# A change to a kernel

A Trainium2 kernel in raw Bass. Each change is traced through the code before it is run; then its result is given, and at the end why.

## The inputs

From the reference program:

~~~python
kernel_name = 'mk_hybrid_d1_jaxref_r8_6d8276'
~~~

The reference program's inputs, by name, type and shape:

~~~text
L0_attn_a_x: float32 [4, 1024, 256]
L0_attn_a_W_rvk: float32 [768, 256]
L0_attn_a_W_out: float32 [256, 256]
L0_attn_a_time_decay: float32 [256]
L0_attn_a_time_first: float32 [256]
L0_attn_b_wq: float32 [256, 256]
L0_attn_b_bq: float32 [256]
L0_attn_b_wk: float32 [256, 256]
L0_attn_b_bk: float32 [256]
L0_attn_b_wv: float32 [256, 256]
L0_attn_b_bv: float32 [256]
L0_attn_b_wg: float32 [256, 256]
L0_attn_b_bg: float32 [256]
L0_attn_b_wo: float32 [256, 256]
L0_attn_b_bo: float32 [256]
L0_attn_b_gn_w: float32 [256]
L0_attn_b_gn_b: float32 [256]
L0_attn_b_gamma: float32 [16]
L0_ffn_router_w: float32 [256, 64]
L0_ffn_router_bias: float32 [64]
L0_ffn_wg: float32 [64, 256, 64]
L0_ffn_wu: float32 [64, 256, 64]
L0_ffn_wd: float32 [64, 64, 256]
L0_ffn_swg: float32 [2, 256, 256]
L0_ffn_swu: float32 [2, 256, 256]
L0_ffn_swd: float32 [2, 256, 256]
~~~

## The kernel

This version passes the check below. Parts that the changes do not touch are left out, as marked.

~~~python
from contextlib import ExitStack
import concourse.bass as bass
from concourse import mybir
P = 128
F32 = mybir.dt.float32
BF16 = mybir.dt.bfloat16
I32 = mybir.dt.int32
U32 = mybir.dt.uint32
ALU = mybir.AluOpType
ACT = mybir.ActivationFunctionType
AX_X = mybir.AxisListType.X
EPS = 1e-5
class Arena:
    def __init__(self, tensor, floats):
        self.tensor, self.floats, self.at = tensor, floats, 0
# ... lines 16 to 42 left out
class Chain:
    def __init__(self, engine, sem, per_turn=0, turn=0, before=0):
        self.engine, self.sem, self.n = engine, sem, 0
        self.base = per_turn * turn + before
# ... lines 47 to 49 left out
    def settled(self):
        self.engine.wait_ge(self.sem, self.base + self.n)
# ... lines 52 to 58 left out
def time_mix(nc, k, x, w_rvk, w_out, time_decay, time_first):
    B, T, C = x.shape
    TB = T // P
    CH = C // P
    N = 512
    BLK = N // P
    HALVES = B * T // N
# ... lines 66 to 69 left out
    arena = k.arena
    arena.at = 0
# ... lines 72 to 75 left out
    first = arena.take(CH)
# ... lines 77 to 80 left out
    moments = arena.take(HALVES, BLK, 2)
    rstd = arena.take(HALVES, BLK)
    offset = arena.take(HALVES, BLK)
    xn = arena.take(2, BLK, C)
    xnt = arena.take(2, CH, N)
# ... lines 86 to 100 left out
    def place(n):
        return n // (2 * CH), n // CH % 2, n % CH
    with ExitStack() as ctx:
        sem = Sems(nc, ctx, "mix")
        rkv = [[ctx.enter_context(nc.psum_tensor(f"mix_{g}{c}", [P, N], F32)) for g in "kvr"] for c in range(2)]
        banks = [ctx.enter_context(nc.psum_tensor(f"mix_{g}", [P, N], F32)) for g in ("tp", "op")]
# ... lines 107 to 129 left out
        def _(act):
# ... lines 131 to 138 left out
            def copy_transposes(g):
                for c in range(CH):
                    act.wait_ge(sem("tp_full"), CH * g + c + 1)
                    act.activation(xnt[:, g % 2, c, :], banks[c][:, :], ACT.Copy).then_inc(sem("tp_read"), 1)
# ... lines 143 to 172 left out
            def normalise(g):
# ... lines 174 to 176 left out
                for j in range(BLK):
                    act.activation(xn[:, g % 2, j, :], k.res[:, BLK * g + j, :], ACT.Identity,
                                   bias=offset[:, g, j:j + 1], scale=rstd[:, g, j:j + 1]).then_inc(sem("xn_ready"), 1)
# ... lines 180 to 195 left out
        def _(pe):
            pe.wait_ge(k.const_ready, k.CONSTS)
            def transposes(g):
                for c in range(CH):
                    if g:
                        pe.wait_ge(sem("tp_read"), CH * (g - 1) + c + 1)
                    if g >= 4:
                        pe.wait_ge(sem("op_read"), CH * (g - 4) + c + 1)
                    for j in range(BLK):
                        if c == 0:
                            pe.wait_ge(sem("xn_ready"), BLK * g + j + 1)
                        last = pe.transpose(banks[c][:, j * P:(j + 1) * P], xn[:, g % 2, j, c * P:(c + 1) * P], k.ident[:, :])
                    last.then_inc(sem("tp_full"), 1)
# ... lines 209 to 220 left out
            def output(g):
                pe.wait_ge(sem("y_ready"), CH * (g + 1))
                for i, bank in enumerate(banks):
                    pe.wait_ge(sem("tp_read"), CH * min(g + 3, HALVES - 1) + i + 1)
                    if g:
                        pe.wait_ge(sem("op_read"), CH * (g - 1) + i + 1)
                    for j in range(2):
                        at = (2 * i + j) * P
                        for half in range(CH):
                            last = pe.matmul(bank[:, j * C:(j + 1) * C], yt[:, g % 2, half, at:at + P], wout[:, half, :],
                                             start=half == 0, stop=half == CH - 1)
                    last.then_inc(sem("op_full"), 1)
# ... lines 233 to 245 left out
        def _(pool):
# ... lines 247 to 249 left out
            def power(g):
                pool.wait_ge(sem("var_ready"), g + 1)
                steps.link(pool.tensor_tensor(rstd[:, g], rstd[:, g], k.minus_half[:, 0:BLK], ALU.pow))
                pool.tensor_tensor(offset[:, g], offset[:, g], rstd[:, g], ALU.mult).then_inc(sem("rstd_ready"), 1)
# ... lines 254 to 261 left out
        def _(dve):
# ... lines 263 to 269 left out
            steps = Chain(dve, sem("steps"))
# ... lines 271 to 278 left out
            def statistics(g):
                dve.wait_ge(sem(f"x{g}"), 16)
                for j in range(BLK):
                    steps.step(dve.bn_stats(stats[:, g, j, :], k.res[:, BLK * g + j, :]))
                steps.settled()
                for j in range(BLK):
                    steps.step(dve.bn_aggr(moments[:, g, j, :], stats[:, g, j, :]))
                steps.settled()
                steps.step(dve.tensor_scalar(rstd[:, g], moments[:, g, :, 1], EPS, None, ALU.add))
                steps.link(dve.tensor_scalar(offset[:, g], moments[:, g, :, 0], -1.0, None, ALU.mult))
                dve.sem_inc(sem("var_ready"), 1)
# ... lines 290 to 306 left out
                dve.wait_ge(sem("steps"), steps.n - 1)
# ... lines 308 to 340 left out
class Slots:
    TAIL = 8
    NOWHERE = 32768
# ... lines 344 to 351 left out
class Choices:
    def __init__(self, k, sem, ring, transfers, first=0):
        self.k, self.sem, self.ring, self.transfers, self.first = k, sem, ring, transfers, first
        self.G, self.K = ring.shape[1], ring.shape[2]
# ... lines 356 to 358 left out
    def gather(self, pool, t, apart=False):
        self.free(pool, t)
        for i in range(self.K):
            before = self.K * (t - self.first) + i - 2
            if apart and before >= 0:
                turn, place = divmod(before // self.K, self.G)
                pool.wait_ge(self.sem(f"in{(self.first + place) % self.G}_{i % 2}"),
# ... lines 366 to 376 left out
    def add_part(self, dve, pair, turn, place, i):
        k = self.k
        for j in range(2):
            if i == 0:
                for parity in range(min(self.transfers, 2)):
                    transfers = self.transfers // 2 if self.transfers > 1 else 1
                    dve.wait_ge(self.sem(f"in{place + j}_{parity}"), 16 * transfers * turn + 16 * transfers)
# ... lines 384 to 389 left out
    def add_tile(self, dve, t, turn, place):
        k = self.k
        tile = one_tile(k.res, t)
        for i in range(self.K):
            if i == 0:
                for parity in range(2):
                    dve.wait_ge(self.sem(f"in{place}_{parity}"), 16 * (self.K // 2) * (turn + 1))
# ... lines 397 to 403 left out
def experts(nc, k, phase, turn, scatters, early, sum_tiles, router_w, router_bias, w_gu, w_d, sw_gu, sw_d, out=None, first=None):
    NT, D = k.res.shape[1], k.res.shape[2]
    E = router_w.shape[1]
    F = w_d.shape[1]
    K = 4
    KH = D // P
    BLK = 4
    N = BLK * P
    NB = NT // BLK
    SH = sw_d.shape[0] // P
    NX = k.slots.tiles
    slots = k.slots
# ... lines 416 to 418 left out
    W = x_slots.shape[1]
    arena = k.arena
    arena.at = 0
    TRING, LRING, HRING = 4, 3, SH + 2
    xn = arena.take(NT, W)
# ... lines 424 to 428 left out
    place = arena.take(BLK, E)
    newer = arena.take(BLK, E)
# ... lines 431 to 434 left out
    xnt = [arena.take(KH, N)]
    assert arena.at <= E * D
    wd = arena.take(E, D, at=0)
    arena.at = E * D
# ... lines 439 to 442 left out
    rstd = arena.take(NB, BLK)
    offset = arena.take(NB, BLK)
# ... lines 445 to 468 left out
    moments = arena.take(NB, BLK, 2)
    best = arena.take(BLK, 8)
    which = arena.take(BLK, 8).bitcast(U32)
# ... lines 472 to 476 left out
    arena.at = at_experts
# ... lines 478 to 491 left out
    elif out is None:
        assert arena.at <= arena.floats
    G = 8
    if sum_tiles:
        arena.at = 0
        chosen_y = arena.take(G, K, D)
        late_sgu = arena.take(KH, 2 * SH * P)
        late_sd = arena.take(SH, D)
        late_xn = arena.take(max(len(FFN_LATER), 1), BLK, D)
        late_xnt = arena.take(2, KH * N).rearrange("p r (h n) -> p r h n", n=N)
        GRING, LATE_HRING = 3, 2 * SH
        late_sg = arena.take(GRING, N)
        late_sht = arena.take(LATE_HRING, N)
        assert arena.at <= E * D + 2 * KH * E * F
# ... lines 506 to 513 stand in the diff
    LANDED = 16 * BLK * K
    WD_LOADS = NB + 2
    assert 1 <= FB < NB - AHEAD + 2
    with ExitStack() as ctx:
        sem = Sems(nc, ctx, phase)
# ... lines 519 to 523 left out
        ranks = narrow[3][:, :].rearrange("p (j e) -> p j e", e=E)
        gate_ps = [wide[i][:, 0, :] for i in range(2)]
        up_ps = [wide[i][:, 1, :] for i in range(2)]
# ... lines 527 to 533 stand in the diff
                sp.wait_ge(sem(f"landed{n}"), LANDED)
        handed = {"slots": sem("slots_handed"), "y": sem("y_handed")}
        def hand_over(engine, what):
# ... lines 537 to 540 left out
        def route_sync(sp):
# ... lines 542 to 549 left out
            for n in range(NB):
                if n == NB - 2:
# ... lines 552 to 555 left out
                    sp.dma_start(expert_row[0:1], slots.expert.rearrange("(o n) -> o n", o=1)).then_inc(sem("expert_in"), 16)
# ... lines 557 to 561 left out
                if n < NB - 1:
                    wait_landed(sp, n)
                    if n < DONE:
                        sp.wait_ge(sem("tp_full"), KH * (turn_of[n] + 1))
# ... lines 566 to 569 left out
        def route_tensor(pe):
            def transposes(n, h):
                pe.wait_ge(sem("xn_done"), BLK * (n + 1))
                if turn_of[n]:
                    pe.wait_ge(sem("tp_read"), KH * turn_of[n] + h)
                for j in range(BLK):
                    last = pe.transpose(tp_of(n, h)[:, j * P:(j + 1) * P], xn[:, BLK * n + j, h * P:(h + 1) * P],
                                        k.ident[:, :])
                last.then_inc(sem("tp_full"), 1)
            def logits(n):
                pe.wait_ge(sem("tp_read"), KH * (turn_of[n] + 1))
                if n:
                    pe.wait_ge(sem("lg_copied"), n)
                for j in range(BLK):
                    for h in range(KH):
                        last = pe.matmul(lg[:, j, :], xnt[n % TRING][:, h, j * P:(j + 1) * P], rw[:, h, :],
                                         start=h == 0, stop=h == KH - 1)
                last.then_inc(sem("lg_full"), 1)
            def rank(n):
                pe.wait_ge(sem("chosen_ready"), n + 1)
                if n:
                    pe.wait_ge(sem("ranks_read"), n)
                pe.matmul(ranks[:, 0:BLK, :], k.tri_bf[:, :], chosen[:, :], start=True, stop=False, skip_group_check=True)
                for back in range(1, BLK):
                    pe.matmul(ranks[:, back:BLK, :], k.ones_bf[:, :], chosen[:, 0:(BLK - back) * E],
                              start=False, stop=back == BLK - 1, skip_group_check=True)
                for j in range(BLK):
                    last = pe.matmul(ranks[:, BLK, :], k.ones_bf[:, :], chosen[:, j * E:(j + 1) * E],
                                     start=j == 0, stop=j == BLK - 1, skip_group_check=True)
                last.then_inc(sem("ranked"), 1)
            def gate_up(n, j):
                q = SH * n + j
                pe.wait_ge(sem("tp_read"), KH * (turn_of[n] + 1))
# ... lines 603 to 620 left out
            if first:
                pe.sem_inc(sem("lg_full"), DONE)
                pe.sem_inc(sem("ranked"), DONE)
# ... lines 624 to 669 left out
            pe.wait_ge(sem("tp_full"), KH * NB)
# ... lines 671 to 675 left out
        def route_scalar(act):
# ... lines 677 to 683 left out
            def keep_transposes(n, h):
                act.wait_ge(sem("tp_full"), KH * turn_of[n] + h + 1)
                if n >= TRING:
                    if n - TRING < FB:
                        act.wait_ge(sem("gu_full"), SH * (n - TRING + 1))
                    act.wait_ge(sem("lg_full"), n - TRING + 1)
                act.activation(xnt[n % TRING][:, h, :], tp_of(n, h)[:, :], ACT.Copy).then_inc(sem("tp_read"), 1)
            def keep_logits(n):
                act.wait_ge(sem("lg_biased"), n + 1)
                if n >= LRING:
                    act.wait_ge(sem("picks_done"), n - LRING + 1)
                act.activation(logit[n % LRING], lg[:, :, :], ACT.Copy).then_inc(sem("lg_copied"), 1)
# ... lines 696 to 701 left out
            if first:
                act.sem_inc(sem("xn_done"), BLK * DONE)
                act.sem_inc(sem("lg_copied"), DONE)
                normalise(2)
                for n in (2, 0, 1):
                    keep_transposes(n, 0)
# ... lines 708 to 713 stand in the diff
                normalise(0, 2)
                keep_transposes(0, 0)
                keep_transposes(0, 1)
                normalise(1)
                keep_logits(0)
                keep_transposes(1, 0)
                keep_transposes(1, 1)
                normalise(2)
                keep_transposes(2, 0)
                keep_transposes(2, 1)
                keep_logits(1)
                silu(0, 0)
                normalise(3)
                keep_logits(2)
# ... lines 728 to 748 left out
            act.wait_ge(sem("tp_read"), KH * NB)
# ... lines 750 to 752 left out
            hand_over(act, "slots")
        def route_gpsimd(pool):
            pool.iota(tile_no[0:NX // 2], [[P, 2]], base=0, channel_multiplier=2 * P,
                      allow_small_or_imprecise_dtypes=True).then_inc(sem("tables"), 1)
            powers = Chain(pool, sem("power_steps"))
            def power(first, end):
                pool.wait_ge(sem("var_ready"), end)
                powers.link(pool.tensor_tensor(rstd[:, first:end], rstd[:, first:end],
                                               k.minus_half[:, 0:BLK * (end - first)].rearrange("p (n j) -> p n j", j=BLK),
                                               ALU.pow))
# ... lines 763 to 788 stand in the diff
                                                out_offset=bass.IndirectOffsetOnAxis(ap=slot[:, t, i:i + 1], axis=0))\
                            .then_inc(sem(f"landed{n}"), 16)
                if n == DONE and first:
                    power(SEEN + 2, NB)
                if n == 1 and not first:
                    power(5, NB)
            pool.wait_ge(sem("moments_ready"), NB)
            hand_over(pool, "slots")
        def route_vector(dve):
            steps = Chain(dve, sem("steps"))
            def statistics(n):
                for j in range(BLK):
                    steps.step(dve.bn_stats(stats[:, j, :], k.res[:, BLK * n + j, :]))
                steps.settled()
                for j in range(BLK):
                    steps.step(dve.bn_aggr(moments[:, n, j], stats[:, j, :]))
                steps.settled()
                steps.step(dve.tensor_scalar(rstd[:, n], moments[:, n, :, 1], EPS, None, ALU.add))
                steps.link(dve.tensor_scalar(offset[:, n], moments[:, n, :, 0], -1.0, None, ALU.mult))
                dve.sem_inc(sem("var_ready"), 1)
# ... lines 809 to 837 left out
            def slots_of(n):
# ... lines 839 to 885 left out
            def pick_gates(n):
                by_choice = hot[n % LRING].rearrange("p (t i) e -> p t i e", i=K)
                dve.wait_ge(sem("lg_copied"), n + 1)
                steps.link(dve.tensor_tensor(picked.rearrange("p (t i) e -> p t i e", i=K), by_choice,
                                             logit[n % LRING].unsqueeze(2).to_broadcast([P, BLK, K, E]), ALU.mult))
                steps.link(dve.tensor_reduce(gate[:, BLK * n:BLK * (n + 1), :].rearrange("p t i -> p (t i)"), picked,
                                             AX_X, ALU.add))
                dve.sem_inc(sem("picks_done"), 1)
# ... lines 894 to 904 left out
            def name_pages():
# ... lines 906 to 908 left out
                dve.wait_ge(sem("tables"), 1)
# ... lines 910 to 915 left out
            if first:
                dve.sem_inc(sem("var_ready"), SEEN)
                dve.sem_inc(sem("lg_biased"), DONE)
                dve.sem_inc(sem("ranks_read"), DONE)
# ... lines 920 to 933 stand in the diff
                normalise_first(2)
                for n in range(2, 5):
                    statistics(n)
                choose(0)
                slots_of(0)
                statistics(5)
                choose(1)
                slots_of(1)
                multiply(0, 0)
                choose(2)
                pick_gates(0)
                multiply(0, 1)
                slots_of(2)
                pick_gates(1)
                statistics(6)
# ... lines 949 to 999 left out
        def experts_sync(sp):
# ... lines 1001 to 1009 left out
            sp.wait_ge(sem(f"landed{NB - 1}"), LANDED)
# ... lines 1011 to 1032 left out
            def transposes(n):
                pe.wait_ge(exp_sem(f"x_in{n % XRING}"), 16 * (n // XRING + 1))
                if n >= 2:
                    pe.wait_ge(exp_sem("xt_read"), n - 1)
                for j in range(2):
                    for h in range(KH):
                        last = pe.transpose(xt_ps[n % 2][:, (j * KH + h) * P:(j * KH + h + 1) * P],
                                            xin[:, n % XRING, j, h * P:(h + 1) * P], k.ident[:, :])
                last.then_inc(exp_sem("xt_full"), 1)
# ... lines 1042 to 1210 left out
        choices = Choices(k, sum_sem, chosen_y, 1) if sum_tiles else None
# ... lines 1212 to 1228 left out
        def sum_tensor(pe):
            def transposes(m, h):
                pe.wait_ge(sum_sem("xn_done"), m + 1)
                if m or h:
                    pe.wait_ge(sum_sem("tp_read"), KH * m + h)
                for j in range(BLK):
                    last = pe.transpose(tp[:, j * P:(j + 1) * P], late_xn[:, m, j, h * P:(h + 1) * P], k.ident[:, :])
                last.then_inc(sum_sem("tp_full"), 1)
            def gate_up(q):
                m, j = q // SH, q % SH
                pe.wait_ge(sum_sem("tp_read"), KH * (m + 1))
# ... lines 1240 to 1276 left out
        def sum_scalar(act):
# ... lines 1278 to 1285 left out
            def keep_transposes(m, h):
                act.wait_ge(sum_sem("tp_full"), KH * m + h + 1)
                if m >= 2:
                    act.wait_ge(sum_sem("gu_full"), SH * (m - 1))
                act.activation(late_xnt[:, m % 2, h, :], tp[:, :], ACT.Copy).then_inc(sum_sem("tp_read"), 1)
# ... lines 1291 to 1366 left out
        def _(dve):
            route_vector(dve)
            experts_vector(dve)
# ... lines 1370 to 1376 stand in the diff
        self.landed = k.first_landed
        self.D = k.res.shape[2]
        self.BLK, self.K, self.E = 4, k.gate.shape[2], experts
        BLK, K, E, R = self.BLK, self.K, self.E, self.ROUTED
        KH, NB = self.D // P, k.res.shape[1] // BLK
        W = self.D + k.slots.TAIL
        here = arena.at
        arena.at = arena.floats - (NB + 8) * E - 192
        self.TOP = arena.at
        self.ends = arena.take(NB, E)
        self.count = arena.take(2, E)
        self.rows = arena.take(2, E).bitcast(I32)
        self.place_of = arena.take(E)
# ... lines 1390 to 1406 stand in the diff
        self.chosen = [arena.take(BLK * E // 2).bitcast(BF16) for _ in range(R)]
        self.slot_f = arena.take(BLK * K)
        self.row = arena.take(BLK * K).bitcast(I32)
        self.within = arena.take(BLK * K).bitcast(I32)
        self.odd = arena.take(BLK * K).bitcast(I32)
        self.over = arena.take(E).bitcast(I32)
# ... lines 1413 to 1420 stand in the diff
        arena.at = here
    def load(self, sp):
# ... lines 1423 to 1425 left out
    def statistics(self, dve, steps, n):
        for j in range(self.BLK):
            steps.step(dve.bn_stats(self.stats[:, j, :], self.k.res[:, self.BLK * n + j, :]))
        steps.settled()
        for j in range(self.BLK):
            steps.step(dve.bn_aggr(self.moments[:, n, j], self.stats[:, j, :]))
        steps.settled()
        steps.step(dve.tensor_scalar(self.rstd[:, n], self.moments[:, n, :, 1], EPS, None, ALU.add))
        steps.link(dve.tensor_scalar(self.offset[:, n], self.moments[:, n, :, 0], -1.0, None, ALU.mult))
        dve.sem_inc(self.sem("first_var"), 1)
    def power(self, pool, powers, first, end):
        pool.wait_ge(self.sem("first_var"), end)
        here = self.rstd[:, first:end]
        powers.link(pool.tensor_tensor(here, here, self.k.minus_half[:, 0:self.BLK * (end - first)]
                                       .rearrange("p (n j) -> p n j", j=self.BLK), ALU.pow))
        pool.tensor_tensor(self.offset[:, first:end], self.offset[:, first:end], here, ALU.mult)\
            .then_inc(self.sem("first_rstd"), end - first)
    def normalise(self, act, t):
        n, j = t // self.BLK, t % self.BLK
        act.wait_ge(self.sem("first_rstd"), n + 1)
        act.activation(self.xn[:, t, 0:self.D], self.k.res[:, t, :], ACT.Identity, bias=self.offset[:, n, j:j + 1],
                       scale=self.rstd[:, n, j:j + 1]).then_inc(self.sem("first_xn"), 1)
# ... lines 1448 to 1455 stand in the diff
            last.then_inc(self.sem("first_tp"), 1)
    def keep_transposes(self, act, n, banks):
        for h, bank in enumerate(banks):
            act.wait_ge(self.sem("first_tp"), 2 * n + h + 1)
            act.activation(self.xnt[n][:, h, :], bank[:, :], ACT.Copy).then_inc(self.sem("first_xnt"), 1)
    def logits_of(self, bank, n):
        at = n * self.BLK * self.E
        return bank[:, at:at + self.BLK * self.E].rearrange("p (j e) -> p j e", e=self.E)
    def logits(self, pe, n, bank):
        pe.wait_ge(self.sem("first_w"), 32)
        pe.wait_ge(self.sem("first_xnt"), 2 * self.ROUTED)
        lg = self.logits_of(bank, n)
        for j in range(self.BLK):
            for h in range(2):
                last = pe.matmul(lg[:, j, :], self.xnt[n][:, h, j * P:(j + 1) * P], self.rw[:, h, :],
                                 start=h == 0, stop=h == 1)
        last.then_inc(self.sem("first_lg"), 1)
    def keep_logits(self, act, bank):
        act.wait_ge(self.sem("first_lg"), self.ROUTED)
        act.activation(self.logit.rearrange("p n j e -> p (n j e)"), bank[:, 0:self.ROUTED * self.BLK * self.E], ACT.Copy)\
            .then_inc(self.sem("first_logit"), 1)
    def choose(self, dve, steps, n):
        BLK, K, E = self.BLK, self.K, self.E
# ... lines 1479 to 1498 left out
    def rank(self, pe, n, bank):
        BLK, E = self.BLK, self.E
# ... lines 1501 to 1503 left out
        if n:
            pe.wait_ge(self.sem("first_read"), n)
# ... lines 1506 to 1513 left out
    def pick_gates(self, dve, steps, n):
        BLK, K, E = self.BLK, self.K, self.E
        steps.link(dve.tensor_tensor(self.picked.rearrange("p (t i) e -> p t i e", i=K),
                                     self.hot[n].rearrange("p (t i) e -> p t i e", i=K),
                                     self.logit[:, n].unsqueeze(2).to_broadcast([P, BLK, K, E]), ALU.mult))
        steps.link(dve.tensor_reduce(self.k.gate[:, BLK * n:BLK * (n + 1), :].rearrange("p t i -> p (t i)"), self.picked,
                                     AX_X, ALU.add))
    def places(self, dve, steps, n, bank):
        BLK, K, E = self.BLK, self.K, self.E
# ... lines 1523 to 1525 left out
        place, count, rows, ends, shift = self.place, self.count, self.rows, self.ends, self.shift
# ... lines 1527 to 1533 left out
        dve.sem_inc(self.sem("first_read"), 1)
# ... lines 1535 to 1549 left out
    def slots_of(self, dve, steps, n):
        BLK, K, E = self.BLK, self.K, self.E
        now = n % 2
        steps.link(dve.tensor_tensor(self.picked.rearrange("p (t i) e -> p t i e", i=K),
                                     self.hot[n].rearrange("p (t i) e -> p t i e", i=K),
                                     self.place.unsqueeze(2).to_broadcast([P, BLK, K, E]), ALU.mult))
# ... lines 1556 to 1562 left out
        dve.sem_inc(self.sem("first_slots"), 1)
# ... lines 1564 to 1566 left out
        steps.step(dve.tensor_tensor(self.place_of, self.count[:, now], self.shift, ALU.add))
        steps.link(dve.tensor_tensor(self.rows_of, self.rows[:, now], self.shift, ALU.add))
    def number_pairs(self, pool):
# ... lines 1570 to 1583 stand in the diff
def retention(nc, k, w_qk, w_vg, w_o, b_q, b_k, b_vg, b_o, gn_w, gn_b, gamma, sw_gu, sw_d, router_w, router_bias, batches):
    B = batches
    NT, D = k.res.shape[1], k.res.shape[2]
    TB = NT // B
    HEADS = gamma.shape[0]
    DH = D // HEADS
    CH = D // P
    HC = HEADS // CH
    GR = 4
    BLK = 4
    N = BLK * P
    T = TB * P
    H = TB // BLK
    COUNT = float(T * DH)
    assert DH * 2 * GR == P and H == 2 and CH == 2
    arena = k.arena
    arena.at = 0
    G = TB
# ... lines 1602 to 1616 left out
    moments = arena.take(BLK, 2)
    rstd = arena.take(BLK)
    offset = arena.take(BLK)
    xn = arena.take(TB, D)
    xnt = arena.take(H, CH, N)
# ... lines 1622 to 1631 left out
    update = arena.take(CH, P)
# ... lines 1633 to 1638 left out
    W = 3 * P + 1
# ... lines 1640 to 1649 left out
    first = FirstBlocks(k, router_w.shape[1], router_w, router_bias, masked_at + GR * 4 * P)
# ... lines 1651 to 1665 left out
    with ExitStack() as ctx:
        sem = Sems(nc, ctx, "ret")
        first.sem = sem
        choices = Choices(k, sem, chosen_y, k.gate.shape[2])
# ... lines 1670 to 1673 left out
        sc = [bank(f"sc{g}") for g in range(GR)]
# ... lines 1675 to 1685 left out
        PJ_T = 3 * CH
# ... lines 1687 to 1699 left out
        def _(sp):
# ... lines 1701 to 1732 left out
            sp.wait_ge(sem("added"), 2 * choices.K * (TB // 2 * (B - 1) + BLK // 2))
            first.load(sp)
        @block.tensor
        def _(pe):
# ... lines 1737 to 1790 left out
            def chunks(b):
                def output_of(j):
# ... lines 1793 to 1795 left out
                    pe.wait_ge(sem("masked_ready"), GR * (TB * b + j + 1))
# ... lines 1797 to 1813 left out
                for j in range(TB):
# ... lines 1815 to 1820 left out
                    for c in range(CH):
                        for g in range(GR):
                            if c == 0:
                                pe.wait_ge(sem("sc_read"), GR * (TB * b + j) + g + 1)
# ... lines 1825 to 1844 left out
            def output(b, last_one=False):
                for i in range(TB // 2):
                    pe.wait_ge(sem("rt_read"), RT_TURN * b + TB + 2 + max(i, 1))
                    if i == 0 and not last_one:
                        pe.wait_ge(sem("gated"), CH * (b + 1))
                    if i % (BLK // 2) == 0 and last_one:
                        pe.wait_ge(sem("gated"), CH * (b + 1 + i // (BLK // 2)))
                    for j in range(2):
                        for c in range(CH):
                            at = (2 * i + j) * P
                            last = pe.matmul(outs[i % 2][:, j * D:(j + 1) * D], ret[:, c, at:at + P], wo[:, c, :],
                                             start=c == 0, stop=c == CH - 1)
                    last.then_inc(sem("rt_full"), 1)
# ... lines 1858 to 1885 left out
            for g in range(GR):
                pe.matmul(sc[g][:, :], reverse, turned[:, g].rearrange("p c q n -> p (c q n)"), start=True, stop=True)\
                    .then_inc(sem("decay_turned"), 1)
            for b in range(B - 1):
                ending = b == B - 2
                chunks(b)
                transpose_x(b + 1, 0)
# ... lines 1893 to 1921 stand in the diff
        @block.scalar
        def _(act):
# ... lines 1924 to 1939 left out
            def normalise(b, h):
                act.wait_ge(sem("rstd_ready"), H * b + h + 1)
                for j in range(BLK):
                    act.activation(xn[:, BLK * h + j, :], one_tile(k.res, TB * b + BLK * h + j), ACT.Identity,
                                   bias=offset[:, j:j + 1], scale=rstd[:, j:j + 1]).then_inc(sem("xn_ready"), 1)
# ... lines 1945 to 1947 left out
            def copy_xt(b, h, first=False):
                act.wait_ge(sem("tp_full"), tp_project(b, h, first) + 1)
                act.activation(xnt[:, h, 0, :], tpx[0][:, :], ACT.Copy).then_inc(sem("tp_read"), 1)
                act.wait_ge(sem("tx_full"), H * b + h + 1)
                act.activation(xnt[:, h, 1, :], tpx[1][:, :], ACT.Copy).then_inc(sem("tx_read"), 1)
# ... lines 1953 to 1955 left out
            def add_bias(b, h, uses):
# ... lines 1957 to 1979 left out
            def chunks(b):
                for j in range(TB):
# ... lines 1982 to 1986 left out
                    if b == B - 2 and j >= TB // 2:
                        act.wait_ge(sem("added"), 2 * choices.K * (TB // 2 * (B - 1) + BLK // 2))
# ... lines 1989 to 2011 left out
            add_bias(0, 0, range(2 * CH))
            normalise(0, 1)
            act.wait_ge(sem("w_vg"), 16 * LOADS)
            add_bias(0, 0, range(2 * CH, PJ_T))
            copy_xt(0, 1, first=True)
            add_bias(0, 1, range(PJ_T))
            for g in range(GR):
                act.wait_ge(sem("decay_turned"), g + 1)
                act.activation(decay[:, g].rearrange("p c q n -> p (c q n)"), sc[g][:, :], ACT.Copy)\
                    .then_inc(sem("decay_ready"), 1)
            for b in range(B - 1):
                chunks(b)
# ... lines 2024 to 2034 stand in the diff
                copy_xt(b + 1, 1)
                add_bias(b + 1, 1, range(3))
                squares(b)
                add_bias(b + 1, 1, range(3, PJ_T))
            chunks(B - 1)
            squares(B - 1)
# ... lines 2041 to 2047 left out
        def _(pool):
            powers_made = Chain(pool, sem("power_steps"))
            def layernorm_power(n):
                pool.wait_ge(sem("var_ready"), n + 1)
                powers_made.link(pool.tensor_tensor(rstd, rstd, k.minus_half[:, 0:BLK], ALU.pow))
                pool.tensor_tensor(offset, offset, rstd, ALU.mult).then_inc(sem("rstd_ready"), 1)
# ... lines 2054 to 2075 left out
            def constants():
# ... lines 2077 to 2081 left out
                pool.affine_select(out=reverse, in_=reverse, compare_op=ALU.not_equal, fill=1.0, base=1 - P,
                                   pattern=[[1, P]], channel_multiplier=1).then_inc(sem("reverse"), 1)
                pool.wait_ge(sem("blocks"), 1)
                cells = blocks.rearrange("p (a b) -> p a b", b=DH)
                pool.affine_select(out=cells, in_=cells, compare_op=ALU.is_ge, fill=0.0, base=0,
                                   pattern=[[-DH, HC], [0, DH]], channel_multiplier=1).then_inc(sem("blocks"), 1)
                pool.wait_ge(sem("blocks"), 2)
                pool.affine_select(out=cells, in_=cells, compare_op=ALU.is_ge, fill=0.0, base=DH - 1,
                                   pattern=[[DH, HC], [0, DH]], channel_multiplier=-1).then_inc(sem("blocks"), 1)
# ... lines 2091 to 2112 left out
            for b in range(B - 1):
# ... lines 2114 to 2128 left out
                if more:
                    gather(b + 2, range(4, 6))
                if b == B - 3:
# ... lines 2132 to 2143 stand in the diff
            dve.sem_inc(sem("rt_read"), 1)
            dve.sem_inc(sem("up_read"), 1)
            dve.sem_inc(sem("pjv_read"), 2)
            def statistics(b, h):
                choices.settled(dve, TB // 2 * b + BLK // 2 * (h + 1))
# ... lines 2149 to 2155 left out
                for j in range(BLK):
                    steps.step(dve.bn_aggr(moments[:, j, :], stats[:, j, :]))
# ... lines 2158 to 2176 left out
            def keep_values(b, h):
                for m in range(PJ_T, PJ_USES):
                    dve.wait_ge(sem("pj_full"), pj_project(b, h) + m + 1)
                    for i in range(2):
                        t = BLK * h + 2 * (m - PJ_T) + i
                        place = values[:, t].rearrange("p g (s d) -> p g s d", d=DH)[:, :, 0:3:2, :]
# ... lines 2183 to 2185 left out
            def chunk(b, j):
# ... lines 2187 to 2189 left out
                for g in range(GR):
                    dve.wait_ge(sem("sc_full"), GR * (TB * b + j) + g + 1)
                    dve.tensor_tensor(masked[:, j % 2, g, :], sc[g][:, :], decay[:, g].rearrange("p c q n -> p (c q n)"),
                                      ALU.mult).then_inc(sem("sc_read"), 1)
                dve.wait_ge(sem("sc_read"), GR + GR * (TB * b + j + 1))
                dve.sem_inc(sem("masked_ready"), GR)
# ... lines 2196 to 2246 left out
            def output(b, pairs=range(TB // 2)):
                dve.wait_ge(sem("bias_added"), b + 1)
                for i in pairs:
                    dve.wait_ge(sem("rt_full"), RT_TURN * b + TB + 2 + i + 1)
                    tiles = k.res[:, bass.ds(TB * b + 2 * i, 2), :]
                    dve.tensor_tensor(tiles, tiles, outs[i % 2][:, :].rearrange("p (j d) -> p j d", d=D), ALU.add)\
                        .then_inc(sem("rt_read"), 1)
# ... lines 2254 to 2298 left out
            dve.wait_ge(sem("decay_ready"), GR)
            dve.sem_inc(sem("sc_read"), GR)
# ... lines 2301 to 2306 left out
            looking = Chain(dve, sem("first_steps"))
            for b in range(B - 1):
# ... lines 2309 to 2311 left out
                add_choices(b + 1, 3)
                if b == B - 2:
                    statistics(b + 1, 1)
# ... lines 2315 to 2330 stand in the diff
                    statistics(b + 1, 1)
                    if b == B - 3:
                        first.statistics(dve, looking, 0)
# ... lines 2334 to 2336 left out
                    if b == B - 3:
                        first.statistics(dve, looking, 1)
# ... lines 2339 to 2341 left out
                    output(b, range(2))
                    add_tile(b + 2, 3)
                    output(b, range(2, TB // 2))
                    statistics(b + 2, 0)
            chunks(B - 1)
# ... lines 2347 to 2356 stand in the diff
class Kept:
    CONSTS = 7
    def __init__(self, nc, ctx):
# ... lines 2360 to 2373 left out
        self.slots = Slots(nc, 32 * P, 256, 64, 4)
# ... lines 2375 to 2379 left out
        self.arena = Arena(sb("arena", [P, floats], F32), floats)
# ... lines 2381 to 2388 left out
    def make_constants(self, pool):
# ... lines 2390 to 2396 left out
        pool.iota(self.iota64[:, :], [[1, 64]], base=0, channel_multiplier=0,
                  allow_small_or_imprecise_dtypes=True).then_inc(made, 1)
        pool.wait_ge(made, self.CONSTS)
        pool.affine_select(out=self.ident[:, :], in_=self.ident[:, :], compare_op=ALU.not_equal, fill=1.0, base=0,
                           pattern=[[-1, P]], channel_multiplier=1).then_inc(self.const_ready, 1)
        pool.affine_select(out=self.tri_bf[:, :], in_=self.tri_bf[:, :], compare_op=ALU.is_gt, fill=0.0, base=0,
                           pattern=[[1, P]], channel_multiplier=-1).then_inc(self.const_ready, 1)
# ... lines 2404 to 2411 left out
        first = retention(nc, k, w_qk, w_vg, w_o, b_q, b_k, b_vg, b_o, gn_w, gn_b, gamma, sw_gu, sw_d, router_w, router_bias, x.shape[0])
# ... lines 2413 to 2419 left out
    D = g[a + "x"].shape[-1]
# ... lines 2421 to 2452 left out
~~~

## The check

Each version is built for the chip and then run in the instruction-level simulator with its race detector on. The run must end, and the outputs must be finite and agree with the reference within bounds. A version can fail by a data race, a semaphore race, a deadlock, NaN or inf, wrong values, a read of memory that it has not written, or a refusal by the build. The simulator fills memory that was never written with NaN and refuses most reads of bytes that still belong to an earlier tile.

## Change 1, to the kernel above

~~~diff
--- before.py
+++ after.py
@@ -506,8 +506,9 @@
     if first:
         ends, count, rows = first.ends, first.count, first.rows
         place_of, rows_of, shift = first.place_of, first.rows_of, first.shift
-    SEEN = first.BLOCKS if first else 0
+    SEEN = first.SEEN if first else 0
     DONE = first.ROUTED if first else 0
+    SENT = first.SENT if first else 0
     order = [DONE] + list(range(DONE)) + list(range(DONE + 1, NB))
     turn_of = {n: at for at, n in enumerate(order)}
     AHEAD = 3
@@ -527,7 +528,7 @@
         def tp_of(n, h):
             return narrow[1][:, :] if turn_of[n] == 0 and h else tp
         def wait_landed(sp, n):
-            if n < DONE:
+            if n < SENT:
                 for parity in range(2):
                     sp.wait_ge(first.landed[parity], LANDED // 2 * (n + 1))
             else:
@@ -708,6 +709,7 @@
                     keep_transposes(n, 1)
                 keep_logits(2)
                 silu(0, 0)
+                act.wait_ge(sem("first_picked"), 1)
                 normalise(3)
                 silu(0, 1)
             else:
@@ -763,26 +765,31 @@
                 pool.tensor_tensor(offset[:, first:end], offset[:, first:end], rstd[:, first:end], ALU.mult)\
                     .then_inc(sem("moments_ready"), end - first)
             if scatters:
-                pool.iota(xn[:, BLK * DONE:, D + K:D + 2 * K], [[K * P, NT - BLK * DONE], [1, K]],
-                          base=K * P * BLK * DONE - slots.NOWHERE, channel_multiplier=K,
-                          allow_small_or_imprecise_dtypes=True).then_inc(sem("tables"), 1)
+                number_pairs = lambda: pool.iota(xn[:, BLK * DONE:, D + K:D + 2 * K], [[K * P, NT - BLK * DONE], [1, K]],
+                                                 base=K * P * BLK * DONE - slots.NOWHERE, channel_multiplier=K,
+                                                 allow_small_or_imprecise_dtypes=True)
             else:
                 pool.memset(xn[:, :, D:W], 0.0).then_inc(sem("tables"), 1)
             if first:
                 pool.sem_inc(sem("moments_ready"), SEEN)
-                power(SEEN, SEEN + 2)
             else:
                 power(0, 1)
                 power(1, 2)
                 power(2, 5)
             pool.wait_ge(k.slots_zeroed, 16 * k.ZEROINGS)
-            pool.wait_ge(sem("tables"), 2)
-            for n in range(DONE, NB):
+            if not first:
+                pool.wait_ge(sem("tables"), 2)
+            for n in range(SENT, NB):
                 pool.wait_ge(sem("xn_done"), BLK * (n + 1))
                 pool.wait_ge(sem("slots_ready"), n + 2 if n else 1)
                 for j in range(BLK):
                     if n == 0 and j == BLK // 2:
                         pool.wait_ge(sem("slots_ready"), 2)
+                    if first and n == SENT and j == BLK // 2:
+                        power(SEEN, SEEN + 2)
+                        pool.wait_ge(sem("first_picked"), 1)
+                        number_pairs().then_inc(sem("tables"), 1)
+                        pool.wait_ge(sem("tables"), 2)
                     t = BLK * n + j
                     for i in range(K):
                         pool.indirect_dma_start(out=x_slots, in_=xn[:, t, :], in_offset=None,
@@ -920,14 +927,16 @@
                 dve.sem_inc(sem("chosen_ready"), DONE)
                 dve.sem_inc(sem("picks_done"), DONE)
                 dve.sem_inc(sem("slots_ready"), DONE + 1)
+                first.pick_gates(dve, steps, 1)
+                dve.sem_inc(sem("first_picked"), 1)
+                statistics(3)
                 statistics(4)
-                statistics(5)
                 choose(2)
                 multiply(0, 0)
                 slots_of(2)
                 multiply(0, 1)
-                statistics(6)
-                statistics(7)
+                for n in range(5, NB):
+                    statistics(n)
             else:
                 statistics(0)
                 statistics(1)
@@ -1370,7 +1379,7 @@
             if sum_tiles:
                 sum_vector(dve)
 class FirstBlocks:
-    BLOCKS, ROUTED = 4, 2
+    SEEN, ROUTED, SENT = 3, 2, 1
     def __init__(self, k, experts, router_w, router_bias, spare_at):
         arena, self.k, self.sem = k.arena, k, None
         self.router_w, self.router_bias = router_w, router_bias
@@ -1390,17 +1399,20 @@
         self.rows_of = arena.take(E)
         self.shift = arena.take(E)
         self.stats = arena.take(BLK, 6)
-        self.moments = arena.take(self.BLOCKS, BLK, 2)
-        self.rstd = arena.take(self.BLOCKS, BLK)
-        self.offset = arena.take(self.BLOCKS, BLK)
+        self.moments = arena.take(self.SEEN, BLK, 2)
+        self.rstd = arena.take(self.SEEN, BLK)
+        self.offset = arena.take(self.SEEN, BLK)
         arena.at = 0
         self.xn = arena.take(BLK * R, W)
+        self.xnt = [arena.take(KH, BLK * P), arena.take(KH, BLK * P, at=spare_at)]
         self.rw = arena.take(KH, E)
         self.bias = arena.take(E)
+        assert arena.at >= 3 * BLK * W
         self.logit = arena.take(R, BLK, E)
-        self.xnt = [arena.take(KH, BLK * P), arena.take(KH, BLK * P, at=spare_at)]
         self.EARLY_END = arena.at
         arena.at = 4 * K * self.D
+        self.place = arena.take(BLK, E)
+        self.newer = arena.take(BLK, E)
         self.biased = arena.take(BLK, E)
         self.best = arena.take(BLK, 8)
         self.which = arena.take(BLK, 8).bitcast(U32)
@@ -1413,8 +1425,7 @@
         self.fresh = arena.take(E)
         self.since = arena.take(E)
         self.moved = arena.take(E)
-        self.place = arena.take(BLK, E)
-        self.newer = arena.take(BLK, E)
+        arena.at = max(arena.at, 5 * BLK * W)
         self.picked = arena.take(BLK * K, E)
         self.hot = [arena.take(BLK * K * E // 2).bitcast(BF16).rearrange("p (t e) -> p t e", e=E) for _ in range(R)]
         assert arena.at <= 8 * K * self.D
@@ -1448,8 +1459,8 @@
     def transposes(self, pe, n, banks):
         pe.wait_ge(self.sem("first_xn"), self.BLK * (n + 1))
         for h, bank in enumerate(banks):
-            if n:
-                pe.wait_ge(self.sem("first_xnt"), 2 * (n - 1) + h + 1)
+            if n and h:
+                pe.wait_ge(self.sem("first_xnt"), 1)
             for j in range(self.BLK):
                 last = pe.transpose(bank[:, j * P:(j + 1) * P], self.xn[:, self.BLK * n + j, h * P:(h + 1) * P],
                                     self.k.ident[:, :])
@@ -1570,14 +1581,14 @@
         K, D = self.K, self.D
         pool.iota(self.xn[:, :, D + K:D + 2 * K], [[K * P, self.BLK * self.ROUTED], [1, K]], base=-self.k.slots.NOWHERE,
                   channel_multiplier=K, allow_small_or_imprecise_dtypes=True).then_inc(self.sem("first_numbers"), 1)
-    def scatter(self, pool, n, turns):
+    def scatter(self, pool):
         pool.wait_ge(self.sem("first_numbers"), 1)
-        pool.wait_ge(self.sem("first_xn"), self.BLK * (n + 1))
-        pool.wait_ge(self.sem("first_slots"), n + 1)
-        for at in turns:
-            t, i = self.BLK * n + at // self.K, at % self.K
-            if self.K * t + i >= 2:
-                pool.wait_ge(self.landed[at % 2], 16 * ((self.K * t + i) // 2))
+        pool.wait_ge(self.sem("first_xn"), self.BLK)
+        pool.wait_ge(self.sem("first_slots"), 1)
+        for at in range(self.BLK * self.K):
+            t, i = at // self.K, at % self.K
+            if at >= 2:
+                pool.wait_ge(self.landed[at % 2], 16 * (at // 2))
             pool.indirect_dma_start(out=self.k.slots.x, in_=self.xn[:, t, :], in_offset=None,
                                     out_offset=bass.IndirectOffsetOnAxis(ap=self.k.slot[:, t, i:i + 1], axis=0))\
                 .then_inc(self.landed[at % 2], 16)
@@ -1893,29 +1904,28 @@
                 if ending:
                     pe.wait_ge(sem("sc_read"), GR + GR * TB * (b + 1))
                     first.transposes(pe, 0, sc[1:3])
+                    first.transposes(pe, 1, sc[0:2])
                 pe.wait_ge(sem("rt_read"), RT_TURN * b + TB + 1)
                 pe.wait_ge(sem("up_read"), 1 + UP_TURN * (b + 1))
                 project(b + 1, 0, range(CH))
                 if ending:
-                    first.transposes(pe, 1, sc[1:3])
+                    first.logits(pe, 0, sc[2])
+                    first.logits(pe, 1, sc[2])
                 project(b + 1, 0, range(CH, 2 * CH))
-                if ending:
-                    first.logits(pe, 0, sc[1])
-                    first.logits(pe, 1, sc[1])
                 group_sum(b, 0)
                 project(b + 1, 0, range(2 * CH, PJ_USES))
                 if ending:
-                    first.rank(pe, 0, sc[2])
+                    first.rank(pe, 0, sc[1])
                 transpose_x(b + 1, 1)
                 project(b + 1, 1, range(5))
-                if ending:
-                    first.rank(pe, 1, sc[2])
                 group_sum(b, 1)
                 project(b + 1, 1, range(5, PJ_USES))
                 output(b)
             pe.wait_ge(sem("first_logit"), 1)
-            pe.wait_ge(sem("first_read"), 2)
+            pe.wait_ge(sem("first_read"), 1)
             chunks(B - 1)
+            pe.wait_ge(sem("sc_read"), GR + GR * TB * B)
+            first.rank(pe, 1, sc[1])
             group_sum(B - 1, 0)
             group_sum(B - 1, 1)
             output(B - 1, last_one=True)
@@ -2024,11 +2034,10 @@
                 copy_xt(b + 1, 0)
                 if b == B - 2:
                     first.keep_transposes(act, 0, sc[1:3])
+                    first.keep_transposes(act, 1, sc[0:2])
                     add_bias(b + 1, 0, range(CH))
-                    first.keep_transposes(act, 1, sc[1:3])
-                    add_bias(b + 1, 0, range(CH, 2 * CH))
-                    first.keep_logits(act, sc[1])
-                    add_bias(b + 1, 0, range(2 * CH, PJ_T))
+                    first.keep_logits(act, sc[2])
+                    add_bias(b + 1, 0, range(CH, PJ_T))
                 else:
                     add_bias(b + 1, 0, range(PJ_T))
                 normalise(b + 1, 1)
@@ -2132,12 +2141,9 @@
                     first.power(pool, powers_made, 0, 2)
             pool.wait_ge(sem("added"), 2 * choices.K * (TB // 2 * (B - 1) + BLK // 2))
             first.number_pairs(pool)
-            first.scatter(pool, 0, range(BLK * choices.K))
+            first.scatter(pool)
             first.power(pool, powers_made, 2, 3)
-            first.scatter(pool, 1, range(6))
             group_power(B - 1)
-            first.scatter(pool, 1, range(6, BLK * choices.K))
-            first.power(pool, powers_made, 3, 4)
         @block.vector
         def _(dve):
             dve.sem_inc(sem("tp_read"), 1)
@@ -2315,16 +2321,13 @@
                     first.choose(dve, looking, 0)
                     mean(b)
                     keep_values(b + 1, 0)
+                    first.places(dve, looking, 0, sc[1])
+                    first.slots_of(dve, looking, 0)
                     first.choose(dve, looking, 1)
-                    first.places(dve, looking, 0, sc[2])
-                    first.slots_of(dve, looking, 0)
                     variance(b)
                     gate(b)
                     keep_values(b + 1, 1)
-                    first.places(dve, looking, 1, sc[2])
-                    output(b, range(2))
-                    first.slots_of(dve, looking, 1)
-                    output(b, range(2, TB // 2))
+                    output(b)
                     first.statistics(dve, looking, 2)
                 else:
                     mean(b)
@@ -2347,10 +2350,10 @@
             first.pick_gates(dve, looking, 0)
             sum_rows(B - 1)
             mean(B - 1)
-            first.pick_gates(dve, looking, 1)
+            first.places(dve, looking, 1, sc[1])
             variance(B - 1)
             gate_last(B - 1)
-            first.statistics(dve, looking, 3)
+            first.slots_of(dve, looking, 1)
             output(B - 1)
             dve.wait_ge(sem("rt_read"), 1 + RT_TURN * B)
     return first
~~~

### Trace

1. Hunks in order.
- experts constants: `SEEN` becomes 3 and `SENT` 1 is added; `DONE` stays 2.
- `wait_landed`: block 1 now uses `sem("landed1")`, block 0 still uses `first.landed`.
- `route_scalar`: a wait on `first_picked` before `normalise(3)`.
- `route_gpsimd`: the iota over `xn` tails and `power(SEEN, SEEN + 2)` move into the scatter loop at block 1, j=2; the loop starts at `SENT`.
- `route_vector`: `first.pick_gates(dve, steps, 1)`, the `first_picked` increment, statistics 3 and 4, later 5 to 7.
- `FirstBlocks`: `moments`, `rstd`, `offset` shrink; `xnt`, `rw`, `bias`, `logit`, `place`, `newer` move, and `biased` to `moved` with them.
- `transposes`/`scatter`: new bank waits; only block 0 is scattered.
- retention tensor and scalar: transposes to `sc[1:3]` and `sc[0:2]`, logits in `sc[2]`, rank in `sc[1]`, rank 1 after the last chunks.
- retention pool and vector: scatter of block 1 and statistics 3 go; `places(1)` and `slots_of(1)` move to the end.

2. Low-arena layout, with D=256, W=264, E=64, R=2, K=4. `xn` is 0..2112, `xnt[0]` 2112..3136, `rw` 3136..3264, `bias` 3264..3328, `logit` 3328..3840. The new assert compares 3328 with 3*4*264 = 3168 and holds. This takes `take(..., at=spare_at)` to leave `arena.at` alone; the body is left out, but `wd = arena.take(E, D, at=0)` followed by `arena.at = E * D` fits that reading. `place` is 4096..4352, `newer` 4352..4608, `picked` starts at or above 5280, and `hot` must end by 8192, the unchanged assert. `picked` plus `hot` takes 2048, so there is room from 5280.

3. Does `rw` at its new place get loaded while the gather ring is live? `first.load(sp)` follows the wait on `added` for half of the last batch. Everything below 4096 lies in ring slots 0 to 3, the same half the old `rw` was in. `place` and `newer` move within the upper half and are written by the vector engine, after its last `add_choices`. Closed.

4. Which experts writes hit `logit[:, 1]`, `hot[1]` and `picked` before `first.pick_gates(.., 1)` reads them? Experts' `xn` block 2 is 2112..3168, below `logit`. Block 3 is 3168..4224 and covers `logit`; `act.wait_ge(sem("first_picked"), 1)` stands before `normalise(3)`, and blocks 4 onward follow it on the scalar queue. The pool iota writes columns D+K..D+2K of tiles 8 to 31, which cut through `logit` and `hot`; it now follows `pool.wait_ge(sem("first_picked"), 1)`. `wd` block loads 0 and 1 stay under 2112 if each covers its block's rows (those lines are left out). `dve.sem_inc(sem("first_picked"), 1)` follows a `steps.link`, whose name and use point to a settled chain. The Trainium skill's VectorE page says that the DRAIN does not make a same-engine read-after-write safe, so the link matters; both operations of `pick_gates` use it. Experts' own small buffers begin at or above 32*264 = 8448, above 8192. Closed.

5. Pool loop in experts, n=1. `xn_done` needs 8: the scalar engine adds `BLK * DONE` = 8. `slots_ready` needs 3: the vector engine adds `DONE + 1` = 3, before `pick_gates`. After j=0,1 comes `power(3, 5)`, waiting `var_ready` 5: the initial 3 plus statistics 3 and 4, which precede `choose(2)`. `moments_ready` goes 3 to 5, so `normalise(2)` passes at once and `normalise(3)` after. `tables` reaches 2 by the iota. n=2 needs `slots_ready` 4 from `slots_of(2)`, then `power(5, 8)` needs `var_ready` 8.

6. Can that last wait close a cycle? The vector engine reaches statistics 5 after `multiply(0, 1)`, hence after `silu(0, 1)`, hence after `normalise(3)`, which needs only `moments_ready` 4 and `first_picked`. `slots_of(2)` needs the block 2 logits and rank; `keep_logits(2)` precedes `normalise(3)`. Block 5, formerly powered early, now depends on `power(5, 8)`; the scalar loop that normalises it is after `silu(0, 1)`. The tensor engine's loop order is left out, so a rank 2 queued behind a block 5 transpose cannot be excluded, though nothing printed suggests it.

7. If `scatters` holds without `first`, the lambda never runs and `tables` stops at 1 under the wait for 2. Which calls exist? Their lines are left out. Retention gathers with `k.gate.shape[2]` transfers per tile, the later sum with 1, so pair-number scattering fits the call with `first`; the other call takes the memset. The printed lines do not show such a failing call.

8. `landed` counts. Block 0: 16 copies alternate parity, 8*16 = 128 each, equal to `LANDED // 2`. Block 1: 16*16 = 256 on `landed1`, equal to `LANDED`. Block 1's pair numbers in the `xn` tails were written by `first.number_pairs` over all 8 tiles, and `k.slot` by `slots_of(1)` in retention. Closed.

9. PSUM in the ending turn. `sc_read` full frees `sc[0]` to `sc[2]`. Transposes 0 write `sc[1]`, `sc[2]`; transposes 1 write `sc[0]` freely and `sc[1]` after `first_xnt` 1, the scalar read of `sc[1]`. The scalar waits `first_tp` 1,2 then 3,4, in the matching order. Logits wait `first_xnt` 4, so `sc[2]` has been read. `rank(0)` in `sc[1]` follows the same wait, with the second copy of `sc[1]` included in 4. No two engines meet in one bank.

10. Does transposing block 1 early stall? It needs `first_xn` 8. The normalise calls are left out, but the `added` wait in the scalar `chunks` at j>=4 places them before `copy_xt`, and they do not wait for later tensor work. Scalar then does `copy_xt(b + 1, 0)`, fed by the earlier `transpose_x(b + 1, 0)`, then both copies. `xnt[1]` lies in the second `masked` turn: its write follows `first_tp`, issued after the chunk matmuls, and TensorE matmuls complete in program order by the Trainium skill's TensorE page. The next `masked` write follows `first_logit`. Closed.

11. Vector order in the ending turn: `choose(0)`, `mean`, `keep_values`, `places(0)` (needs rank 0, after the projections that `keep_values` uses), `slots_of(0)`, `choose(1)`, `variance`. Tensor needs no rank 1 here. `group_sum(b, 1)` waits for scalar squares after `mean`. No cycle.

12. Last batch. Before `chunks(B - 1)` tensor waits `first_logit` 1 (frees `sc[2]`) and `first_read` 1 (frees `sc[1]`). After it, `sc_read` must reach GR+GR*TB*B: GR initial plus GR per chunk for TB*B chunks, exact. `rank(1)` then writes idle `sc[1]`; `places(1)` comes after `mean(B - 1)`, whose `group_sum` is behind `rank(1)`, which depends only on `choose(1)`. `place` is reused after `slots_of(0)`, on the same engine. Pool: `scatter` needs `first_slots` 1, `power(2, 3)` needs `first_var` 3 from `statistics(2)` in turn B-2, both before `group_power(B - 1)`.

13. No fault is established. The riskiest new access is the late read of `logit[:, 1]` and `hot[1]` in experts, over which `xn` is rebuilt; `act.wait_ge(sem("first_picked"), 1)` and its pool twin close it. What remains is the unseen loop order of step 6 and the calls of step 7. The forecast is a pass.

Verdict before the run: it passes the check (chance of passing: 80 in 100).

### Result

The version passed the check.

## Why change 1 passed

A near version failed with a data race:

~~~text
RaceCondition: Single-core race (core 0)
READ(arena) without proper synchronization with prior op WRITE(arena) which is Pool instruction #759, but this READ is only synchronized with Pool instructions through #757.
Prior Instruction I-21266 :  PL Iota out=[dt.float32@arena_set+2372:[[44288, 128], [264, 24], [1, 4]]] pattern=[[512, 24], [1, 4]] base=-28672 channel_multiplier=4  update:S[moe2_tables]++1
Current Instruction I-22361 : DVE TensorTensor out=[dt.float32@arena_set+5504:[[44288, 128], [1, 1024]]] in=[dt.bfloat16@arena_set+14080:[[88576, 128], [1, 1024]], dt.float32@arena_set+3584:[[44288, 128], [64, 4], [0, 4], [1, 64]]] op=AluOpType.mult  update:S[moe2_steps]++1
~~~

From that version to this one:

~~~diff
--- before.py
+++ after.py
@@ -766,7 +766,7 @@
                     .then_inc(sem("moments_ready"), end - first)
             if scatters:
-                pool.iota(xn[:, BLK * DONE:, D + K:D + 2 * K], [[K * P, NT - BLK * DONE], [1, K]],
-                          base=K * P * BLK * DONE - slots.NOWHERE, channel_multiplier=K,
-                          allow_small_or_imprecise_dtypes=True).then_inc(sem("tables"), 1)
+                number_pairs = lambda: pool.iota(xn[:, BLK * DONE:, D + K:D + 2 * K], [[K * P, NT - BLK * DONE], [1, K]],
+                                                 base=K * P * BLK * DONE - slots.NOWHERE, channel_multiplier=K,
+                                                 allow_small_or_imprecise_dtypes=True)
             else:
                 pool.memset(xn[:, :, D:W], 0.0).then_inc(sem("tables"), 1)
@@ -778,5 +778,6 @@
                 power(2, 5)
             pool.wait_ge(k.slots_zeroed, 16 * k.ZEROINGS)
-            pool.wait_ge(sem("tables"), 2)
+            if not first:
+                pool.wait_ge(sem("tables"), 2)
             for n in range(SENT, NB):
                 pool.wait_ge(sem("xn_done"), BLK * (n + 1))
@@ -787,4 +788,7 @@
                     if first and n == SENT and j == BLK // 2:
                         power(SEEN, SEEN + 2)
+                        pool.wait_ge(sem("first_picked"), 1)
+                        number_pairs().then_inc(sem("tables"), 1)
+                        pool.wait_ge(sem("tables"), 2)
                     t = BLK * n + j
                     for i in range(K):
~~~

The riskiest access is the moved `first.pick_gates(dve, steps, 1)`. It now runs inside `experts`, while the same arena bytes become `xn`. With W = 264, `xn` block 3 covers 3168..4224 and `logit` covers 3328..3840. The Pool iota writes four floats in each of tiles 8 to 31, starting at float 2372.

The near version issued that iota at the start of `route_gpsimd`. Its message names the Iota at `arena_set+2372`, step 264, and a DVE multiply reading `arena_set+3584`. That read is `logit[:, 1]`, 3584..3840. The sixth iota row lands at 2372 + 5*264 = 3692, inside it. The read was synchronised with Pool only through #757; the iota is #759.

Here the iota is wrapped in `number_pairs` and issued only after `pool.wait_ge(sem("first_picked"), 1)`. The vector engine raises that semaphore after `pick_gates`. The scalar twin, `act.wait_ge(sem("first_picked"), 1)`, stands before `normalise(3)`. Block 2 ends at 3168, so `normalise(2)` needs no such wait.

In the passing kernel before the change both picks ran in `retention`, before the `experts` iota. The deciding rule comes from the message: a read and a write of the same bytes by two engines need a semaphore chain between them. The Trainium skill's overview says likewise that engines synchronise only through semaphores.

On a chip. No chip run of this version is shown, and a pass in the simulator leaves that open.

The trace in hindsight. The forecast was right. Step 4 decided it: it placed `logit` in block 3, saw the iota cut through it, and closed both with `first_picked`. The message's 2372, 3584 and 5504 agree with the layout of step 2.

Step 12 is false in "which depends only on `choose(1)`". `rank(1)` also waits for `first_read` 1, raised by `places(0)`, and stands behind the `sc_read` wait; both are met.

Steps 2, 6, 7, 10 and 11 rested partly on left-out lines: the `take` body, the tensor loop order, the calls of `experts`, the normalise calls and `group_sum`. The result settles the doubts of steps 6 and 7 for this run in the simulator.

To carry over. When a read is moved into a later phase that rebuilds the same arena, compute which rows of every new writer cross its bytes, strided tail writes included, and check that each writing engine waits for that read.
